# Reordering of the Vector engine's steps in the first layer's pair pipeline: one-hot building, hot sums and window accumulation

A Trainium2 kernel in raw Bass, reviewed for correctness before it was run.

## The reference

~~~python
import numpy as np
import jax
import jax.numpy as jnp
def _softmax(x, axis=-1):
    return jax.nn.softmax(x, axis=axis)
def _gelu(x):
    return jax.nn.gelu(x, approximate=True)
def _silu(x):
    return jax.nn.silu(x)
def _sigmoid(x):
    return jax.nn.sigmoid(x)
def _layernorm(x, axis=-1, eps=1e-05):
    m = jnp.mean(x, axis=axis, keepdims=True)
    v = jnp.var(x, axis=axis, keepdims=True)
    return (x - m) / jnp.sqrt(v + eps)
def _scatter_add(tgt, idx, src, axis=0):
    return tgt.at[idx].add(src)
def _segment_sum(src, seg, n):
    return jax.ops.segment_sum(src, seg, n)
kernel_name = 'mk_gnn_preln_d2_gnn_r8_4cfd62'
def setup_inputs(seed: int=0):
    np.random.seed(seed)
    _w = jnp.asarray
    def _rec_inputs():
        import jax
        import jax.numpy as jnp
        _gk = jax.random.key(seed)
        x = -0.0003713 + 1 * jax.random.normal(jax.random.fold_in(_gk, 1), (6250, 128), jnp.float32)
        src = jax.random.randint(jax.random.fold_in(_gk, 2), (200000,), 0, 6250, jnp.int32)
        dst = jnp.minimum((6250 * jax.random.uniform(jax.random.fold_in(_gk, 3), (200000,)) ** 2.0).astype(jnp.int32), 49999)
        _o = jnp.argsort(dst, stable=True)
        src = src[_o]
        dst = dst[_o]
        edge_attr_64 = 0.000102155 + 1.00015 * jax.random.normal(jax.random.fold_in(_gk, 11), (200000, 64), jnp.float32)
        edge_weight = jax.random.uniform(jax.random.fold_in(_gk, 13), (200000,), jnp.float32, 0.0, 0.999999)
        return (x, src, dst, edge_attr_64, edge_weight)
    x, src, dst, edge_attr_64, edge_weight = _rec_inputs()
    def _L0_gnn_setup():
        import jax, jax.numpy as jnp
        import numpy as np
        N_NODES = 12500
        N_EDGES = 62500
        IN_CH = 128
        EDGE_CH = 64
        def _glorot(key, shape):
            fan_in, fan_out = (shape[0], shape[1])
            lim = (6.0 / (fan_in + fan_out)) ** 0.5
            return jax.random.uniform(key, shape, jnp.float32, -lim, lim)
        key = jax.random.key(seed)
        ks = jax.random.split(key, 14)
        x = jax.random.normal(ks[0], (N_NODES, IN_CH), jnp.float32)
        edge_index = jax.random.randint(ks[1], (2, N_EDGES), 0, N_NODES, jnp.int64)
        edge_attr = jax.random.normal(ks[2], (N_EDGES, EDGE_CH), jnp.float32)
        timestamps = jax.random.uniform(ks[3], (N_EDGES,), jnp.float32)
        We1 = _glorot(ks[4], (EDGE_CH, 2 * EDGE_CH))
        be1 = jnp.zeros((2 * EDGE_CH,), jnp.float32)
        We2 = _glorot(ks[5], (2 * EDGE_CH, IN_CH))
        be2 = jnp.zeros((IN_CH,), jnp.float32)
        Wt = _glorot(ks[6], (1, IN_CH))
        bt = jnp.zeros((IN_CH,), jnp.float32)
        Wn1 = _glorot(ks[7], (2 * IN_CH, IN_CH))
        bn1 = jnp.zeros((IN_CH,), jnp.float32)
        Wn2 = _glorot(ks[8], (IN_CH, IN_CH))
        bn2 = jnp.zeros((IN_CH,), jnp.float32)
        return {'x': x, 'edge_index': edge_index, 'edge_attr': edge_attr, 'timestamps': timestamps, 'We1': We1, 'be1': be1, 'We2': We2, 'be2': be2, 'Wt': Wt, 'bt': bt, 'Wn1': Wn1, 'bn1': bn1, 'Wn2': Wn2, 'bn2': bn2}
    _L0_gnn_all = _L0_gnn_setup()
    _L0_gnn_in = {k: v for k, v in _L0_gnn_all.items() if k in ('We1', 'be1', 'We2', 'be2', 'Wt', 'bt', 'Wn1', 'bn1', 'Wn2', 'bn2')}
    del _L0_gnn_all
    def _L1_gnn_setup():
        import jax, jax.numpy as jnp
        import numpy as np
        N_NODES = 6250
        key = jax.random.key(seed)
        ks = jax.random.split(key, 5)
        d_in, d_out = (128, 128)
        x = jax.random.normal(ks[0], (N_NODES, d_in), dtype=jnp.float32)
        edge_index = jax.random.randint(ks[1], (2, 100000), 0, N_NODES, dtype=jnp.int64)
        W1 = jax.random.normal(ks[2], (d_in, d_out), dtype=jnp.float32) * (1.0 / np.sqrt(d_in))
        b1 = jnp.zeros((d_out,), dtype=jnp.float32)
        W2 = jax.random.normal(ks[3], (d_out, d_out), dtype=jnp.float32) * (1.0 / np.sqrt(d_out))
        b2 = jnp.zeros((d_out,), dtype=jnp.float32)
        return {'x': x, 'edge_index': edge_index, 'W1': W1, 'b1': b1, 'W2': W2, 'b2': b2}
    _L1_gnn_all = _L1_gnn_setup()
    _L1_gnn_in = {k: v for k, v in _L1_gnn_all.items() if k in ('W1', 'b1', 'W2', 'b2')}
    del _L1_gnn_all
    return {'x': x, 'src': src, 'dst': dst, 'edge_attr_64': edge_attr_64, 'edge_weight': edge_weight, 'L0_gnn_We1': _L0_gnn_in['We1'], 'L0_gnn_be1': _L0_gnn_in['be1'], 'L0_gnn_We2': _L0_gnn_in['We2'], 'L0_gnn_be2': _L0_gnn_in['be2'], 'L0_gnn_Wt': _L0_gnn_in['Wt'], 'L0_gnn_bt': _L0_gnn_in['bt'], 'L0_gnn_Wn1': _L0_gnn_in['Wn1'], 'L0_gnn_bn1': _L0_gnn_in['bn1'], 'L0_gnn_Wn2': _L0_gnn_in['Wn2'], 'L0_gnn_bn2': _L0_gnn_in['bn2'], 'L1_gnn_W1': _L1_gnn_in['W1'], 'L1_gnn_b1': _L1_gnn_in['b1'], 'L1_gnn_W2': _L1_gnn_in['W2'], 'L1_gnn_b2': _L1_gnn_in['b2']}
def reference(x, src, dst, edge_attr_64, edge_weight, L0_gnn_We1, L0_gnn_be1, L0_gnn_We2, L0_gnn_be2, L0_gnn_Wt, L0_gnn_bt, L0_gnn_Wn1, L0_gnn_bn1, L0_gnn_Wn2, L0_gnn_bn2, L1_gnn_W1, L1_gnn_b1, L1_gnn_W2, L1_gnn_b2):
    import jax
    import jax.numpy as jnp
    def _L0_gnn_ref(x, edge_index, edge_attr, timestamps, We1, be1, We2, be2, Wt, bt, Wn1, bn1, Wn2, bn2):
        import jax, jax.numpy as jnp
        import numpy as np
        N_NODES = 12500
        N_EDGES = 62500
        IN_CH = 128
        EDGE_CH = 64
        def _glorot(key, shape):
            fan_in, fan_out = (shape[0], shape[1])
            lim = (6.0 / (fan_in + fan_out)) ** 0.5
            return jax.random.uniform(key, shape, jnp.float32, -lim, lim)
        ts = timestamps[:, None]
        ef = jax.nn.relu(edge_attr @ We1 + be1) @ We2 + be2
        tw = jax.nn.sigmoid(ts @ Wt + bt)
        ef = ef * tw
        row, col = (edge_index[0], edge_index[1])
        combined = jnp.concatenate([x[row], ef], axis=1)
        msg = jax.nn.relu(combined @ Wn1 + bn1) @ Wn2 + bn2
        out = jax.ops.segment_sum(msg, col, num_segments=x.shape[0])
        return out + x
    def _L1_gnn_ref(x, edge_index, W1, b1, W2, b2):
        import jax, jax.numpy as jnp
        import numpy as np
        N_NODES = 6250
        src, dst = (edge_index[0], edge_index[1])
        agg = jax.ops.segment_sum(x[src], dst, num_segments=x.shape[0])
        h = x + agg
        h = jax.nn.relu(h @ W1 + b1)
        h = h @ W2 + b2
        return jax.nn.relu(h)
    edge_index = jnp.stack([src, dst])
    h = jnp.maximum(_layernorm(x, axis=-1), 0.0)
    x = x + _L0_gnn_ref(h, edge_index, edge_attr_64, edge_weight, L0_gnn_We1, L0_gnn_be1, L0_gnn_We2, L0_gnn_be2, L0_gnn_Wt, L0_gnn_bt, L0_gnn_Wn1, L0_gnn_bn1, L0_gnn_Wn2, L0_gnn_bn2)
    h = jnp.maximum(_layernorm(x, axis=-1), 0.0)
    x = x + _L1_gnn_ref(h, edge_index, L1_gnn_W1, L1_gnn_b1, L1_gnn_W2, L1_gnn_b2)
    return x
_drawn_inputs = setup_inputs
def setup_inputs(seed=0):
    import zlib
    import numpy as np
    out = dict(_drawn_inputs(seed))
    spreads = {'L0_gnn_be1': (0.0, 0.1),
     'L0_gnn_be2': (0.0, 0.1),
     'L0_gnn_bt': (0.0, 0.65),
     'L0_gnn_bn1': (0.0, 0.1),
     'L0_gnn_bn2': (0.0, 0.1),
     'L1_gnn_b1': (0.0, 2.0),
     'L1_gnn_b2': (0.0, 2.0)}
    factors = {'edge_weight': 45.774, 'L0_gnn_Wt': 7.198}
    for name, (base, spread) in spreads.items():
        noise = np.random.default_rng([zlib.crc32(name.encode()), seed]).standard_normal(out[name].shape)
        drawn = base * np.exp(spread * noise) if base else spread * noise
        out[name] = jnp.asarray(drawn.astype(out[name].dtype))
    for name, factor in factors.items():
        out[name] = (out[name] * factor).astype(out[name].dtype)
    return out
~~~

## The kernel before

This version passed the check below.

Parts that the change does not touch are left out, as marked.

~~~python
from contextlib import ExitStack
import concourse.bass as bass
from concourse import mybir
F32 = mybir.dt.float32
F32R = mybir.dt.float32r
BF16 = mybir.dt.bfloat16
F16 = mybir.dt.float16
I32 = mybir.dt.int32
ALU = mybir.AluOpType
ACT = mybir.ActivationFunctionType
AX = mybir.AxisListType
P = 128
D = 128
K_EDGE = 64
N_NODES = 6250
N_EDGES = 200000
EPS = 1e-5
NT = -(-N_NODES // P)
GT = 7
NG = NT // GT
N_PAD = NT * P
assert NG * GT == NT
TB = 4
BLK = TB * P
RING = 4
NPAIR = -(-N_EDGES // (2 * BLK * RING)) * RING
NBODY = NPAIR // RING
NB = 2 * NPAIR
NTILE = NB * TB
E_PAD = NTILE * P
W_LOG2 = 6
W = 1 << W_LOG2
ACC = N_PAD + W
NBP = 98
NBJ = NB // NBP
assert NBP * NBJ == NB
MAX_SWEEPS = N_PAD // W + 1
FULL_TILES = N_EDGES // P
TAIL = N_EDGES % P
assert TAIL in (0, 32, 64, 96)
CW = 10
TP = NT + NT % 2
CK = CW * TP
VTS = (6, 6, 4, 4)
VT1 = 4
VH = max(VTS) // 2
VH1 = VT1 // 2
CB = 12
LC = NBODY - 1
NW0 = RING * LC
NLB = NW0 // CB
NSTEP = NLB // 2
LBODY = 2 * NSTEP - 1
NWIN = NW0 + CB * NSTEP
NWG = 3
NH = NWIN // NWG
CSUM = CW * NT
C_NODES = NWIN * CW
assert NLB * CB == NW0 and 2 * NSTEP == NLB and NWG * NH == NWIN and NH <= P and CK <= 512 and LBODY + 1 < NBODY
assert len(VTS) == RING
ROUND = 1.5 * 2.0 ** 23
VISIT = 2048
MAX_VISITS = -(-NTILE // min(min(VTS), VT1))
assert all(v % 2 == 0 for v in VTS + (VT1,)) and NTILE < VISIT and VISIT * (NTILE + 1) < 2 ** 24
SLOTS = ((), (), (0, 1, 2), (3, 4, 5), (6, 7), (), (8, 9), (10, 11))
assert sum(SLOTS, ()) == tuple(range(CB))
NP3 = 3
def gnn_program(nc, x, ea, ew, src, src_tiles, dst_tiles, dst_blocks, We1, be1, We2, be2, Wt, bt, Wn1, bn1, Wn2, bn2,
                W1, b1, W2, b2, out):
    ctx = ExitStack()
    with ctx:
        def sb(name, shape, dt=F32):
            return ctx.enter_context(nc.sbuf_tensor(name, shape, dt))
        def sem(name):
            return ctx.enter_context(nc.semaphore(name))
        def dram(name, shape, dt=F32):
            return nc.dram_tensor(name, shape, dt, kind="Internal").ap()
# ... lines 78 to 109 left out
        EC = E_PAD // P
        CROW = CB * CW
        VP = max(max(VTS), VT1)
# ... lines 113 to 124 left out
        KEYS = 2 * (NTILE + VP)
# ... lines 126 to 162 left out
        RROW = RING * 2 * TB * D
# ... lines 164 to 186 left out
        BANK = 512
        ps = ctx.enter_context(nc.psum_tensor("ps", [P, 8 * BANK], F32))
# ... lines 189 to 281 left out
        N_PARAMS = 16
# ... lines 283 to 291 left out
        def early_group(b, u):
            return b + (u * LC - 1) if u else LC - b
        def load_sums(engine, at):
            engine.dma_start(stored_sums.rearrange("p i a n -> p i (a n)"),
# ... lines 296 to 474 left out
        def _(act):
# ... lines 476 to 499 left out
            def message(n, m):
                act.wait_ge(pre_made, n + 2)
                v = msg[:, m, :, :, :].rearrange("p q t d -> p (q t d)")
                act.activation(v, v, ACT.Relu).then_inc(msg_made, 2)
            def pair_step(b, u, since):
                n = b * (2 * RING) + 2 * u
                hidden(n, since == 0)
                weight(b, u)
                if since >= 2:
                    message(n - 4, u % 2)
            def pass_entries():
# ... lines 511 to 525 left out
            def sweep(s, counted):
# ... lines 527 to 530 left out
                if counted:
                    for b in range(1, NBODY):
                        for u in range(RING):
                            pair_step(b, u, RING)
                            store_counts(b, u)
                else:
                    with act.Fori(1, NBODY) as b:
                        for u in range(RING):
# ... lines 539 to 594 left out
        def _(pe):
# ... lines 596 to 670 left out
            def count_early(b, u):
                count_edges(early_group(b, u), b * RING + (u - RING + 1), p_c0, hot_src0, hot_key0, VTS[u], VH)
            def pair_step(b, u, since, window=None):
                n = b * (2 * RING) + 2 * u
                hidden_products(b, u, n, since == 0)
                if since >= 2:
                    message_products(n - 4, u % 2, since == 2)
                if since >= 3:
                    aggregate(n - 6, (u + 1) % 2, since == 3)
                if window:
                    count_early(*window)
                edge_products(n, since == 0)
            def sweep(s, counted):
                for u in range(RING):
# ... lines 685 to 687 left out
                if counted:
                    for b in range(1, NBODY):
                        for u in range(RING):
                            pair_step(b, u, RING, (b, u))
                else:
                    with pe.Fori(1, NBODY) as b:
                        for u in range(RING):
# ... lines 695 to 783 left out
                    pe.wait_ge(hid2_made, m + 1)
                    if m >= 2:
                        pe.wait_ge(out_made, m - 1)
                    for u in range(GT):
                        i = pe.matmul(p_prod[m % 2][:, u, :], stages[m % 2][:, u, :], w2[:, :], start=True, stop=True)
                    i.then_inc(out_mm, 1)
        @block.vector
        def _(dve):
            step = [0]
            def chain(instruction):
                step[0] += 1
                return instruction.then_inc(dve_chain, 1)
            def settle():
                dve.wait_ge(dve_chain, step[0])
            chain(dve.memset(stats[:, :, :], 0.0))
            dve.wait_ge(dst_loaded, 16)
            by_tile = dst_b.rearrange("p j (t c) -> p j t c", t=TB)
            chain(dve.tensor_reduce(tleast[:, :, :], by_tile, AX.X, ALU.min))
            chain(dve.tensor_reduce(tgreat[:, :, :], by_tile, AX.X, ALU.max))
            settle()
            chain(dve.tensor_reduce(least[:, :], tleast[:, :, :], AX.X, ALU.min))
            dve.tensor_reduce(great[:, :], tgreat[:, :, :], AX.X, ALU.max).then_inc(base_made, 2)
            def layer_norm_scales(which):
                m_even, s_even, m_odd, s_odd = (stats[:, :, i] for i in (1, 2, 4, 5))
                chain(dve.tensor_tensor(mean[:, :], m_even, m_odd, ALU.add))
                chain(dve.tensor_tensor(half[:, :], m_even, m_odd, ALU.subtract))
                chain(dve.tensor_tensor(var[:, :], s_even, s_odd, ALU.add))
                settle()
                chain(dve.tensor_scalar(mean[:, :], mean[:, :], 0.5, None, ALU.mult))
                chain(dve.tensor_scalar(half[:, :], half[:, :], 0.5, None, ALU.mult))
                settle()
                chain(dve.tensor_tensor(half[:, :], half[:, :], half[:, :], ALU.mult))
                settle()
                chain(dve.scalar_tensor_tensor(out=var[:, :], in0=var[:, :], scalar=1.0 / D, in1=half[:, :],
                                               op0=ALU.mult, op1=ALU.add))
                settle()
                dve.tensor_scalar(var[:, :], var[:, :], EPS, None, ALU.add).then_inc(var_made, 1)
                dve.wait_ge(root_made, which)
                chain(dve.reciprocal(rstd[:, :], var[:, :]))
                settle()
                dve.scalar_tensor_tensor(out=shift[:, :], in0=mean[:, :], scalar=-1.0, in1=rstd[:, :],
                                         op0=ALU.mult, op1=ALU.mult).then_inc(stats_made, 1)
            for g in range(NG):
                dve.wait_ge(x_loaded[g], 16)
                for t in range(g * GT, (g + 1) * GT):
                    i = dve.bn_stats(stats[:, t, :], xs[:, t, :])
            chain(i)
            settle()
            layer_norm_scales(1)
            dve.wait_ge(base_loaded, 32)
            dve.wait_ge(consts_made, 10)
            chain(dve.tensor_tensor(span_row, great_all[0:1, :], base_all[0:1, :], ALU.subtract))
            chain(dve.tensor_scalar(cand_row, great_all[0:1, :], float(C_NODES), 1024.0, ALU.is_lt, ALU.mult))
            settle()
            chain(dve.tensor_tensor(cand_row, cand_row, blk_up[0:1, :], ALU.add))
            chain(dve.tensor_reduce(params[:, 0:1], span_row, AX.X, ALU.max))
            settle()
            chain(dve.tensor_scalar(cand_row, cand_row, 1.0, None, ALU.subtract))
            chain(dve.tensor_scalar(params[:, 0:1], params[:, 0:1], W_LOG2, None, ALU.logical_shift_right))
            settle()
            chain(dve.tensor_reduce(params[:, 1:2], cand_row, AX.X, ALU.min))
            chain(dve.tensor_scalar(params[:, 0:1], params[:, 0:1], 1, None, ALU.add))
            settle()
            chain(dve.tensor_scalar(params[:, 1:2], params[:, 1:2], 3, None, ALU.logical_shift_right))
            settle()
            chain(dve.tensor_scalar(params[:, 1:2], params[:, 1:2], NBODY - LBODY - 1, None, ALU.min))
            settle()
            chain(dve.tensor_scalar(params[:, 3:4], params[:, 1:2], -1, NBODY, ALU.mult, ALU.add))
            settle()
            dve.tensor_tensor(params[:, 2:3], params[:, 3:4], params[:, 0:1], ALU.mult).then_inc(sweeps_made, 1)
            dve.wait_ge(params_loaded, 16 * N_PARAMS)
            bn1_g = bn1_r[:, :].rearrange("p (a d) -> p a d", a=1).to_broadcast([P, GT, D])
            for g in range(NG + 1):
                if g < NG:
                    x_g = xs[:, g * GT:(g + 1) * GT, :]
                    dve.wait_ge(normed, g + 1)
                    dve.tensor_tensor(x_g, x_g, stages[g % 2], ALU.add).then_inc(xh_made, 1)
                    dve.wait_ge(turned, g + 1)
                    if g >= 2:
                        dve.wait_ge(prod_made, g - 1)
                    dve.tensor_copy(stages2[g % 2], p_turn[g % 2]).then_inc(stage2_made, 1)
                m = g - 1
                if m >= 0:
                    dve.wait_ge(prod_made, m + 1)
                    dve.tensor_tensor(nodes[:, m * GT:(m + 1) * GT, :], p_prod[m % 2], bn1_g, ALU.add)\
                       .then_inc(nodes_made, 1)
            dve.wait_ge(sweeps_made, 1)
            sweeps, start, total, bodies = load_params(dve)
            dve.wait_ge(nodes_made, NG)
            chain(dve.tensor_copy(p_iota, iota_s[:, :]))
            def first_windows():
                chain(dve.tensor_copy(base_now[:, :], base_all[0:1, :]))
                chain(dve.tensor_tensor(rel[:, :].rearrange("p (n t) -> p n t", t=TB),
                                        dst_t[:, :].rearrange("p (n t) -> p n t", t=TB),
                                        base_all[:, :].rearrange("p (n a) -> p n a", a=1).to_broadcast([P, NB, TB]),
                                        ALU.subtract))
                settle()
                chain(dve.memset(rel[:, FULL_TILES + (TAIL > 0):NTILE], -float(2 * N_PAD)))
                if TAIL:
                    chain(dve.memset(rel[TAIL:P, FULL_TILES:FULL_TILES + 1], -float(2 * N_PAD)))
                settle()
            def next_windows(done, n):
                dve.tensor_scalar(rel[:, :], rel[:, :], float(W), None, ALU.subtract).then_inc(done, 1)
                dve.tensor_scalar(base_now[:, :], base_now[:, :], W, N_PAD, ALU.add, ALU.min).then_inc(done, 1)
                dve.wait_ge(done, n * 2 + 2)
                dve.sem_inc(windows_moved, 1)
            iota_t, iota1_t = (p_iota.rearrange("p (a w) -> p a w", a=1).to_broadcast([P, n, W]) for n in (2 * TB, TB))
            def one_hot(to, iota, b, u, q):
                at = b * (RING * 2 * TB) + (2 * u + q) * TB
                r = rel[:, bass.ds(at, TB)].rearrange("p (t a) -> p t a", a=1).to_broadcast([P, TB, W])
                return dve.tensor_tensor(to[:, q, :, :], iota, r, ALU.is_equal)
            dve.wait_ge(dst_tiles_loaded, 16)
            first_windows()
            dve.wait_ge(acc_zeroed, 1)
            chain(dve.memset(p_agg, 0.0))
            def window_base(blk):
                return dve.value_load(base_now[0:1, bass.ds(blk, 1)], min_val=0, max_val=N_PAD)
            def add_sums(total, blk, pairs):
                starts = [window_base(blk + q) for q in (0, 1)]
                dve.wait_ge(agg_mm, pairs)
                for q, at in enumerate(starts):
                    to = acc[:, :, bass.ds(at, W)]
                    dve.wait_ge(acc_added, total + q)
                    dve.tensor_tensor(to, p_agg[:, q, :, :], to, ALU.add).then_inc(acc_added, 1)
            def messages(n, s, b, u):
                dve.wait_ge(pre_mm, n + 2)
                for q in (0, 1):
                    dve.wait_ge(gathered[u][q], (s * NBODY + b) * (16 * TB) + 16 * TB)
                dve.tensor_tensor(msg[:, u % 2, :, :, :].rearrange("p q t d -> p (q t d)"), p_pre2,
                                  rows[:, u, :, :, :].rearrange("p q t d -> p (q t d)"), ALU.add).then_inc(pre_made, 2)
            def pair_hots0(b, u):
                at = b * (RING * 2 * TB) + 2 * u * TB
                r = rel[:, bass.ds(at, 2 * TB)].rearrange("p (t a) -> p t a", a=1).to_broadcast([P, 2 * TB, W])
                dve.tensor_tensor(hot[:, u % 2, :, :, :].rearrange("p q t w -> p (q t) w"), iota_t, r, ALU.is_equal)\
                   .then_inc(hot_made, 2)
            def sum_hots(n, m):
                dve.wait_ge(hot_made, n + 2)
                with nc.allow_low_precision("sums of four zeros and ones"):
                    dve.tensor_reduce(hot_sum[:, m, :, :], hot[:, m, :, :, :].rearrange("p q t w -> p q w t"), AX.X, ALU.add)\
                       .then_inc(hot_summed, 2)
            def weigh(n, u):
                dve.wait_ge(ef_mm, n + 2)
                dve.wait_ge(tw_made, n + 2)
                dve.scalar_tensor_tensor(out=efs[u % 2][:, :, :].rearrange("p q c -> p (q c)"), in0=p_ef2, scalar=be2_c,
                                         in1=tw[:, u, :, :].rearrange("p q c -> p (q c)"), op0=ALU.add, op1=ALU.mult)\
                   .then_inc(ef_made, 2)
            seen = dve.alloc_register("seen")
            dve.reg_mov(seen, 0)
            iota_v = iota_b[:, :].rearrange("p (a c) -> p a c", a=1)
            def window_entry(win, tiles):
                entry = dve.value_load(win_row[0:1, bass.ds(win, 1)], min_val=0, max_val=VISIT * (NTILE + 1) - 1)
                first = entry % VISIT
                visits = nc.s_assert_within((entry // VISIT + (tiles - 1)) // tiles, 1, MAX_VISITS,
                                            skip_runtime_bounds_check_because="the entry's form")
                return win, first, visits
            def window_hots(entry, hots, keys, src_b, key, tiles, half):
                win, first, visits = entry
                with dve.Fori(0, visits) as v:
                    at = nc.s_assert_within(first + v * tiles, 0, NTILE - 1,
                                            skip_runtime_bounds_check_because="the last visit begins at a tile")
                    made = dve.snap(seen, min_val=0, max_val=NWIN * MAX_VISITS * 2)
                    n = tiles // 2
                    for h in (0, 1):
                        dve.wait_ge(c_hot_free, made + (h + 1))
                        half_src = src_b[:, h * n:NTILE + VP][:, bass.ds(at, n)].rearrange("p (t a) -> p t a", a=1)
                        dve.tensor_tensor(hots[:, h * half:h * half + n, :], iota_v.to_broadcast([P, n, P]),
                                          half_src.to_broadcast([P, n, P]), ALU.is_equal)
                        for t in range(n):
                            m = dve.tensor_scalar(keys[:, h * half + t, :], iota_k[:, :], win_off[:, bass.ds(win, 1)],
                                                  key[:, h * n + t:NTILE + VP][:, bass.ds(at, 1)],
                                                  ALU.add, ALU.is_equal)
                        m.then_inc(c_hot, 1)
                    dve.reg_add(seen, seen, 2)
            def edge_keys():
                dve.wait_ge(src_loaded, 16)
                src_b, key = src_b0[:, 0:NTILE], key0[:, 0:NTILE]
                chain(dve.tensor_scalar(src_b, src_i, 1.0 / NT, 0.5 / NT - 0.5, ALU.mult, ALU.add))
                settle()
                chain(dve.tensor_scalar(src_b, src_b, ROUND, None, ALU.add))
                settle()
                chain(dve.tensor_scalar(src_b, src_b, ROUND, None, ALU.subtract))
                settle()
                chain(dve.scalar_tensor_tensor(out=src_t, in0=src_b, scalar=-float(NT), in1=src_i,
                                               op0=ALU.mult, op1=ALU.add))
                settle()
                chain(dve.scalar_tensor_tensor(out=key, in0=dst_t[:, :], scalar=float(TP), in1=src_t,
                                               op0=ALU.mult, op1=ALU.add))
                settle()
                chain(dve.memset(key0[:, FULL_TILES + (TAIL > 0):NTILE + VP], -1.0))
                chain(dve.memset(src_b0[:, NTILE:NTILE + VP], 0.0))
                if TAIL:
                    chain(dve.memset(key[TAIL:P, FULL_TILES:FULL_TILES + 1], -1.0))
                settle()
            def pair_step(s, b, u, since, counted=False):
                blk = b * (2 * RING) + 2 * u
                n = s * NB + blk
                if counted:
                    window_hots(window_entry(early_group(b, u), VTS[u]), hot_src0, hot_key0, src_b0, key0, VTS[u], VH)
                if since >= 2:
                    messages(n - 4, s, b if u >= 2 else b - 1, (u - 2) % RING)
                if since >= 3:
                    add_sums(n - 6, blk - 6, s * NPAIR + b * RING + (u - 2))
                if since >= 2:
                    pair_hots0(b if u >= 2 else b - 1, (u - 2) % RING)
                    sum_hots(n - 4, u % 2)
                weigh(n, u)
            def window_entries(h):
                w = slice(0, NH)
                low, high, first, last, n = (win_n[w, i:i + 1] for i in range(5))
                chain(dve.tensor_scalar(low, win_low[w, :], float(h * NH * CW), None, ALU.add))
                chain(dve.tensor_scalar(high, win_low[w, :], float(h * NH * CW + CW - 1), None, ALU.add))
                settle()
                chain(dve.tensor_scalar(meets[w, :], tleast_all[w, :], high, None, ALU.is_le))
                settle()
                chain(dve.scalar_tensor_tensor(out=meets[w, :], in0=tgreat_all[w, :], scalar=low, in1=meets[w, :],
                                               op0=ALU.is_ge, op1=ALU.mult))
                settle()
                chain(dve.scalar_tensor_tensor(out=firsts[w, :], in0=tile_up[w, :], scalar=-float(NTILE + 1), in1=meets[w, :],
                                               op0=ALU.add, op1=ALU.mult))
                settle()
                chain(dve.tensor_reduce(first, firsts[w, :], AX.X, ALU.min))
                chain(dve.tensor_tensor(meets[w, :], meets[w, :], tile_up[w, :], ALU.mult))
                settle()
                chain(dve.tensor_reduce(last, meets[w, :], AX.X, ALU.max))
                chain(dve.tensor_scalar(first, first, float(NTILE), None, ALU.add))
                settle()
                chain(dve.tensor_scalar(first, first, float(NTILE - 1), None, ALU.min))
                settle()
                chain(dve.tensor_tensor(n, last, first, ALU.subtract))
                settle()
                chain(dve.tensor_scalar(n, n, 1.0, float(VISIT), ALU.max, ALU.mult))
                settle()
                dve.tensor_tensor(win_i[w, h:h + 1], n, first, ALU.add).then_inc(win_made, 1)
            def sweep(s, counted):
                for u in range(RING):
                    pair_step(s, 0, u, u)
                    if counted and u < NWG:
                        window_entries(u)
                    if counted and u == NWG:
                        edge_keys()
                        dve.wait_ge(win_loaded, 16)
                if counted:
                    for b in range(1, NBODY):
                        for u in range(RING):
                            pair_step(s, b, u, RING, True)
                else:
                    with dve.Fori(1, NBODY) as b:
                        for u in range(RING):
                            pair_step(s, b, u, RING)
                messages(s * NB + (NB - 4), s, NBODY - 1, RING - 2)
                add_sums(s * NB + (NB - 6), NB - 6, s * NPAIR + (NPAIR - 2))
                pair_hots0(NBODY - 1, RING - 2)
                sum_hots(s * NB + (NB - 4), 0)
                messages(s * NB + (NB - 2), s, NBODY - 1, RING - 1)
                add_sums(s * NB + (NB - 4), NB - 4, s * NPAIR + (NPAIR - 1))
                pair_hots0(NBODY - 1, RING - 1)
                sum_hots(s * NB + (NB - 2), 1)
                add_sums(s * NB + (NB - 2), NB - 2, s * NPAIR + NPAIR)
                dve.wait_ge(acc_added, s * NB + NB)
            dve.wait_ge(tile_ends_loaded, 32)
            dve.wait_ge(tile_up_made, 1)
            dve.sem_inc(c_hot_free, 2)
            sweep(0, True)
            with dve.If(sweeps > 1):
                with dve.Fori(1, sweeps) as s:
                    next_windows(rel_made, s - 1)
                    sweep(s, False)
            dve.wait_ge(counts_moved, 16)
            def add_bias(g):
                for t in range(g * GT, (g + 1) * GT):
                    i = dve.scalar_tensor_tensor(out=xs[:, t, :], in0=bn2_r[:, :], scalar=count_n[:, t:t + 1],
                                                 in1=xs[:, t, :], op0=ALU.mult, op1=ALU.add)
                i.then_inc(x1_chain, 1)
            add_bias(0)
            for g in range(NG):
                x_g = xs[:, g * GT:(g + 1) * GT, :]
                dve.wait_ge(upd_mm, g + 1)
                dve.wait_ge(x1_chain, g + 1)
                dve.tensor_tensor(x_g, x_g, p_prod[g % 2], ALU.add).then_inc(x1_made, 1)
                if g < NG - 1:
                    add_bias(g + 1)
                dve.wait_ge(x1_made, g + 1)
                for t in range(g * GT, (g + 1) * GT):
                    i = dve.bn_stats(stats[:, t, :], xs[:, t, :])
                i.then_inc(x1_stats, 1)
            dve.wait_ge(x1_stats, NG)
            layer_norm_scales(2)
            first_windows()
            for g in range(NG):
                dve.wait_ge(parts_first, g + 1)
                if g:
                    dve.wait_ge(parts_made, g)
                dve.tensor_tensor(left, nodes[:, g * GT:(g + 1) * GT, :], parts[:, g % 2, :, 0, :], ALU.subtract)\
                   .then_inc(left_made, 1)
                dve.wait_ge(turned1, g + 1)
                dve.tensor_copy(acc_group(g), p_turn[g % 2]).then_inc(acc1_made, 1)
                dve.wait_ge(parts_second, g + 1)
                dve.tensor_tensor(parts[:, g % 2, :, 2, :], left, parts[:, g % 2, :, 1, :], ALU.subtract)\
                   .then_inc(parts_made, 1)
            chain(dve.tensor_scalar(dense_edges, dst_t[:, :], float(C_NODES), -float(2 * N_PAD), ALU.is_lt, ALU.mult))
            settle()
            chain(dve.tensor_tensor(rel[:, :], rel[:, :], dense_edges, ALU.add))
            chain(dve.tensor_copy(p_iota, iota_s[:, :]))
            settle()
            dve.wait_ge(acc1_made, NG)
            def add_sums1(starts, added, total, pairs):
                dve.wait_ge(rows_added, added)
                dve.wait_ge(slot1_free, pairs + RING)
                for q, at in enumerate(starts):
                    to = acc[:, 0, bass.ds(at, W)]
                    dve.wait_ge(acc1_added, total + q)
                    dve.tensor_tensor(to, p_agg[:, q, 0, :], to, ALU.add).then_inc(acc1_added, 1)
            def pair_hots(b, u):
                for q in (0, 1):
                    one_hot(hot1, iota1_t, b, u, q).then_inc(hot1_made, 1)
            def pair_bases(b, u):
                return [window_base(b * (2 * RING) + 2 * u + q) for q in (0, 1)]
            def pair_sums(starts, n, u, added):
                add_sums1(starts, added, n * (2 * RING) + 2 * u, n * RING + u + 1)
            dve.wait_ge(keys_moved, 1)
            for i in (0, 1):
                dve.wait_ge(c_stored[i], 16 + 16 * (NW0 // 2))
            dve.sem_inc(rows_added, 1)
            def add_rows(p_rows, done, at, blocks):
                dve.wait_ge(rows_done, done + 1)
                dve.wait_ge(acc1_added, blocks)
                to = acc[:, 0, bass.ds(at, CROW)]
                dve.tensor_tensor(to, p_rows, to, ALU.add).then_inc(rows_added, 1)
            def add_stored(l, done, blocks):
                add_rows(p_stored, done, l * CROW, blocks)
            def add_own(k, done, blocks):
                add_rows(p_own, done, k * CROW + NLB * CROW, blocks)
            def slot(k, b, u, windows, added):
                at = body_at(start, b)
                pair_hots(at, u)
                starts = pair_bases(at, u)
                for i in windows:
                    window_hots(window_entry(k * CB + (NW0 + i), VT1), hot_src1, hot_key1, src_b1, key1, VT1, VH1)
                pair_sums(starts, b, u, added)
            for u in range(RING):
                slot(0, 0, u, range(4 * u - 4, 4 * u) if u else (), 1 if u < 2 else 2)
                if u == 1:
                    add_stored(0, 0, 4)
            with dve.Fori(1, NSTEP) as k:
                for t in range(2 * RING):
                    b = k * 2 + (t // RING - 1)
                    slot(k, b, t % RING, SLOTS[t], k * 3 + (-1, 0, 1, 1, 2, 2, 2, 2)[t])
                    blocks = b * (2 * RING) + (2 * (t % RING) + 2)
                    if t == 0:
                        add_stored(k * 2 - 1, k * 3 - 2, blocks)
                    if t == 1:
                        add_own(k - 1, k * 3 - 1, blocks)
                    if t == 3:
                        add_stored(k * 2, k * 3, blocks)
            add_stored(NLB - 1, 3 * NSTEP - 2, LBODY * 2 * RING)
            dve.wait_ge(rows_added, 3 * NSTEP)
            add_own(NSTEP - 1, 3 * NSTEP - 1, LBODY * 2 * RING)
            with dve.Fori(LBODY, bodies) as b:
                for u in range(RING):
                    pair_hots(body_at(start, b), u)
                    pair_sums(pair_bases(body_at(start, b), u), b, u, 3 * NSTEP + 1)
            with dve.If(sweeps > 1):
                body = dve.alloc_register("body")
                dve.reg_mov(body, bodies)
                with dve.Fori(1, sweeps) as s:
                    done = dve.snap(body, min_val=0, max_val=MAX_SWEEPS * NBODY)
                    dve.wait_ge(acc1_added, done * (2 * RING))
                    next_windows(rel1_made, s - 1)
                    with dve.Fori(0, bodies) as b:
                        done = dve.snap(body, min_val=0, max_val=MAX_SWEEPS * NBODY)
                        for u in range(RING):
                            pair_hots(body_at(start, b), u)
                            pair_sums(pair_bases(body_at(start, b), u), done, u, 3 * NSTEP + 1)
                        dve.reg_add(body, body, 1)
            b2_g = b2_r[:, :].rearrange("p (a d) -> p a d", a=1).to_broadcast([P, GT, D])
            for g in range(NG):
                x_g, y = xs[:, g * GT:(g + 1) * GT, :], stages2[g % 2]
                dve.wait_ge(out_mm, g + 1)
                dve.tensor_tensor(y, p_prod[g % 2], b2_g, ALU.add).then_inc(out_chain, 1)
                dve.wait_ge(out_chain, g + 1)
                dve.scalar_tensor_tensor(out=x_g, in0=y, scalar=0.0, in1=x_g, op0=ALU.max, op1=ALU.add)\
                   .then_inc(out_made, 1)
def kernel(x, src, dst, edge_attr_64, edge_weight, **w):
    import numpy as np
    import concourse.bacc as bacc
    from concourse.bass_utils import run_bass_kernel_spmd
    x, src, dst, ea, ew = (np.asarray(a) for a in (x, src, dst, edge_attr_64, edge_weight))
    extra = E_PAD - N_EDGES
    src = np.pad(src, (0, extra))
    dst = np.pad(dst, (0, extra), mode="edge")
    ea = np.pad(ea, ((0, extra), (0, 0)))
    arrays = {
        "x": np.pad(x, ((0, N_PAD - N_NODES), (0, 0))).reshape(P, NT * D),
        "ea": ea.reshape(NPAIR, 2, BLK, K_EDGE).transpose(0, 1, 3, 2).reshape(NPAIR, P, BLK),
        "ew": np.pad(ew, (0, extra)).reshape(P, E_PAD // P),
        "src": src.reshape(NPAIR, 2 * TB, P).transpose(0, 2, 1),
        "src_tiles": src.reshape(NTILE, P).T,
        "dst_tiles": dst.reshape(NTILE, P).T,
        "dst_blocks": dst.reshape(NBP, NBJ, BLK),
    }
    names = {"We1": "L0_gnn_We1", "be1": "L0_gnn_be1", "We2": "L0_gnn_We2", "be2": "L0_gnn_be2", "Wt": "L0_gnn_Wt",
             "bt": "L0_gnn_bt", "Wn1": "L0_gnn_Wn1", "bn1": "L0_gnn_bn1", "Wn2": "L0_gnn_Wn2", "bn2": "L0_gnn_bn2",
             "W1": "L1_gnn_W1", "b1": "L1_gnn_b1", "W2": "L1_gnn_W2", "b2": "L1_gnn_b2"}
    for short, name in names.items():
        arrays[short] = np.asarray(w[name])
    arrays = {k: np.ascontiguousarray(a) for k, a in arrays.items()}
    nc = bacc.Bacc("TRN2", target_bir_lowering=False, num_devices=1)
    args = {k: nc.dram_tensor(f"in_{k}", a.shape, mybir.dt.from_np(a.dtype), kind="ExternalInput").ap()
            for k, a in arrays.items()}
    out = nc.dram_tensor("out", (P, NT * D), F32, kind="ExternalOutput").ap()
# ... lines 1194 to 1197 left out
~~~

## The change

In the first layer, each Vector `pair_step` adds gathered rows to the message products, accumulates an older pair's window sums, and builds the one-hots of a newer pair. The change builds those one-hots and their sums directly after `messages`, ahead of `add_sums`. The Vector engine then has useful work while the TensorEngine finishes the aggregate that `add_sums` waits for, and the next aggregate finds its operands ready sooner. No buffer, count or semaphore is added.

~~~diff
--- before.py
+++ after.py
@@ -980,13 +980,12 @@
                 if counted:
                     window_hots(window_entry(early_group(b, u), VTS[u]), hot_src0, hot_key0, src_b0, key0, VTS[u], VH)
                 if since >= 2:
                     messages(n - 4, s, b if u >= 2 else b - 1, (u - 2) % RING)
+                    pair_hots0(b if u >= 2 else b - 1, (u - 2) % RING)
+                    sum_hots(n - 4, u % 2)
                 if since >= 3:
                     add_sums(n - 6, blk - 6, s * NPAIR + b * RING + (u - 2))
-                if since >= 2:
-                    pair_hots0(b if u >= 2 else b - 1, (u - 2) % RING)
-                    sum_hots(n - 4, u % 2)
                 weigh(n, u)
             def window_entries(h):
                 w = slice(0, NH)
                 low, high, first, last, n = (win_n[w, i:i + 1] for i in range(5))
~~~

## The check

The check is the build for the chip, then a run in the instruction-level simulator with its race detector on. The run must end, and the outputs must be finite and agree with the reference within bounds. The ways it can end:

A. it passes
B. a data race: two accesses to the same memory (SBUF, PSUM or DRAM) that nothing orders, a PSUM bank conflict among them
C. a semaphore race: a wait that different increments can meet, or an increment or clear that is not ordered with a wait and can change what the wait sees
D. deadlock or hang: instructions wait on each other for ever, whether the build finds the cycle, the simulator stops, or the run times out
E. NaN or inf turns up in an output or on the way
F. wrong values: finite, but they differ from the reference by more than the check allows
G. a read of memory that was never written or still holds another tile's data, or an access out of bounds
H. the build refuses the kernel: no space, an operand or instruction that the hardware rules do not allow, or a check of the builder such as low-precision accumulation
I. the chip stops the program with an error

## The review, before the run

Let g be the global pair index of a step. After the change the Vector engine runs `messages(g-2)`, `pair_hots0(g-2)`, `sum_hots(g-2)`, `add_sums(g-3)`, `weigh(g)`. The TensorEngine runs `hidden_products(g)`, `message_products(g-2)`, `aggregate(g-3)`, the window count, then `edge_products(g)`.

**`hot` and `hot_sum` reuse.** Both have two halves, so pair g-2 overwrites pair g-4. The previous step's `add_sums(g-4)` executed `dve.wait_ge(agg_mm, pairs)` with pairs = g-3, which covers aggregates 0 to g-4. At b=1, u=0, pair 2 overwrites pair 0. The wait at b=0, u=3 was `agg_mm >= 1`, so pair 0 is finished. `messages` already wrote `msg[:, u % 2]` from this earlier position in the passing version. Safe, assuming `agg_mm` sits on the last aggregate matmul.

**Same-engine order.** `sum_hots` waits `hot_made >= n + 2` before it reads `hot`. Its read of pair g-4 is ordered before the new write through the aggregate and `agg_mm`. Safe.

**Counts.** `hot_made`, `hot_summed`, `acc_added` and `agg_mm` get the same increments in the same sequence. The tail of `sweep` keeps the old order with the same totals. Safe.

**Deadlock.** `aggregate(g-3)` needs the hots of g-3, the message of g-3 and `acc_added` from g-4. All come from step g-1 or earlier of the Vector and Scalar engines. `pair_hots0` has no new wait. `window_hots` stays first in the step. No cycle found.

**Values, shapes, dtypes.** Arguments are unchanged. `rel` only changes between sweeps. Nothing new is read before it is written.

**PSUM bank of `p_iota`.** This place deserves the least trust. `pair_hots0` compares `iota_t` with `rel`, and `iota_t` is a broadcast of `p_iota`, which is in PSUM. Every call is therefore a Vector read of that bank, and the question is who writes the bank meanwhile.

The layout lines are not shown, but the columns can be counted against 8 banks of 512 fp32:
- `p_pre2` holds q·t·d = 2·4·128 = 1024 columns, two banks.
- `p_ef2` holds two blocks of 512, two banks.
- The hidden products of a pair are two blocks of 512, presumably two banks.
- `p_c0` holds CK = 10·50 = 500 columns, nearly one bank.
- `p_agg` holds two blocks by (apparently) two planes by 64 = 256 columns, half a bank.

That fills eight banks. The 64 columns of `p_iota` do not fit beside `p_c0` (564 > 512), so the only natural room is beside `p_agg`. The second `tensor_copy(p_iota, ...)` before layer two fits this, since transposes and products use the whole of PSUM in between.

If the bank is shared, the old order protected it. `add_sums(g-3)` waited for `aggregate(g-3)` before the hots were read from `p_iota`, and `aggregate(g-2)` cannot start until those hots exist. Layer two has the same form, because `pair_hots` follows the previous pair's `pair_sums`.

In the new order the last relevant wait before the `p_iota` read is `pre_mm` for pair g-2. The TensorEngine raises it before it issues `aggregate(g-3)`. That aggregate does not wait for the hots of g-2. Nothing orders its write of `p_agg` against the Vector read of `p_iota`. The first case is b=0, u=3: hots of pair 1 against the aggregate of pair 0. `window_hots` does not help, because its first visit waits only on count matmuls of earlier windows.

The PSUM page of the Trainium skill says that a TensorEngine write and a Vector access in one bank and quadrant collide even at disjoint columns. Both accesses cover all 128 partitions. The roughly 1 µs add in `messages` may often hide the overlap in time, but it gives no ordering.

What remains open is the hidden placement of `p_iota`. If it lies in a bank that no matmul writes during layer one, the change is clean.

Chances: A 0.30, B 0.61, C 0.02, D 0.02, E 0.01, F 0.02, G 0.01, H 0.005, I 0.005.
Forecast: B.

## The result

The version failed with a data race.

~~~text
PsumBankConflict: PSUM bank conflict (core 0): DVE READ(ps) and the earlier PE WRITE(ps) both use PSUM bank 7, partitions 0-31, and nothing orders them: the earlier instruction is PE instruction #137 and engine DVE is only synchronized with PE instructions through #128. Two engines may not access one 2048-byte PSUM bank within the same 32-partition quadrant at the same time, reads included and whether or not their bytes overlap (here partitions 0-0 on PE and 0-127 on DVE): the bank is one single-ported RAM per partition and the hardware does not arbitrate. On trn2 the NEFF runs to completion and NRT reports TRAINIUM_NC_ERROR_TYPE_PSUM_COLLISION (NRT_EXEC_COMPLETED_WITH_ERR, code 1004), a colliding read can return corrupted data and a colliding Activation or DVE write is mostly dropped; measured for every pairing of a PE write, an Activation read or write and a DVE read or write in one block, clean across quadrants and across banks. Order the two with a semaphore wait, or put them on different banks. (neuron-cc's scheduler fences such pairs, in a pass concourse does not run; Tile serializes the accesses to each PSUM bank.)
Prior Instruction I-10711 :  PE Matmult wait:S[hot_summed]>=2 out=[dt.float32@ps_set+3648:[[4096, 1], [128, 2], [1, 64]]] in=[dt.float32r@hot_sum_set:[[256, 128], [1, 128]], dt.float32r@ones_set:[[1, 128], [1, 1]]] start_tensor_calc=True stop_tensor_calc=True tile_size=(128, 32) tile_position=(0, 0)  update:S[agg_mm]++1
Current Instruction I-26831 : DVE TensorTensor out=[dt.float32r@hot_set+512:[[1024, 128], [1, 512]]] in=[dt.float32@ps_set+3840:[[4096, 128], [0, 8], [1, 64]], dt.float32@rel_set+8:[[1568, 128], [1, 8], [0, 64]]] op=AluOpType.is_equal  update:S[hot_made]+=2
~~~

## The repair

A later version passed the same check. Against the failing version:

~~~diff
--- before.py
+++ after.py
@@ -881,19 +881,20 @@
                 chain(dve.memset(rel[:, FULL_TILES + (TAIL > 0):NTILE], -float(2 * N_PAD)))
                 if TAIL:
                     chain(dve.memset(rel[TAIL:P, FULL_TILES:FULL_TILES + 1], -float(2 * N_PAD)))
                 settle()
             def next_windows(done, n):
                 dve.tensor_scalar(rel[:, :], rel[:, :], float(W), None, ALU.subtract).then_inc(done, 1)
                 dve.tensor_scalar(base_now[:, :], base_now[:, :], W, N_PAD, ALU.add, ALU.min).then_inc(done, 1)
                 dve.wait_ge(done, n * 2 + 2)
                 dve.sem_inc(windows_moved, 1)
-            iota_t, iota1_t = (p_iota.rearrange("p (a w) -> p a w", a=1).to_broadcast([P, n, W]) for n in (2 * TB, TB))
+            iota_t, iota1_t = (i.rearrange("p (a w) -> p a w", a=1).to_broadcast([P, n, W])
+                               for i, n in ((iota_s[:, :], 2 * TB), (p_iota, TB)))
             def one_hot(to, iota, b, u, q):
                 at = b * (RING * 2 * TB) + (2 * u + q) * TB
                 r = rel[:, bass.ds(at, TB)].rearrange("p (t a) -> p t a", a=1).to_broadcast([P, TB, W])
                 return dve.tensor_tensor(to[:, q, :, :], iota, r, ALU.is_equal)
             dve.wait_ge(dst_tiles_loaded, 16)
             first_windows()
             dve.wait_ge(acc_zeroed, 1)
             chain(dve.memset(p_agg, 0.0))
             def window_base(blk):
~~~

## Why

The change moves `pair_hots0` ahead of `add_sums` in the Vector engine's `pair_step`. `pair_hots0` does more than write `hot`: it reads `iota_t`, a broadcast of `p_iota`, and `p_iota` is in PSUM.

The addresses show where. The matmul writes `ps_set+3648` with a step of 128 between two runs of 64. The Vector read starts at `ps_set+3840` with 64 columns. A bank is 512 fp32 columns, so bank 7 covers 3584 to 4095 and holds both. The bytes are disjoint, but the bank is the same. The matmul covers only partition 0 and the read covers 0-127, so they meet in quadrant 0-31.

The trip can be counted. The read has `rel_set+8`, and `at = b * (RING * 2 * TB) + 2 * u * TB` gives 8 for b=0, u=1. It also writes `hot_set+512`, the second half of `hot`. These are the hots of pair 1, built in the step b=0, u=3 of the first sweep. The matmul waits for `hot_summed` at 2 and raises `agg_mm`, so it belongs to the aggregate of pair 0.

In that step the TensorEngine runs `message_products` for pair 1 and then `aggregate` for pair 0. The Vector engine passes `dve.wait_ge(pre_mm, n + 2)` in `messages`, which covers only the former, and then reads `p_iota`. The aggregate of pair 0 does not wait for the hots of pair 1: the reported matmul waits for `hot_summed` at 2, which the sums of pair 0 already give. Nothing orders the two.

In the old order `add_sums` ran first. Its `dve.wait_ge(agg_mm, pairs)`, with pairs = 1 here, put the read after the aggregate. The next aggregate then needed the hots just built. That wait existed for `p_agg` but also kept `p_iota` safe.

The repair changes only the generator for `iota_t` and `iota1_t`. `iota_t` now comes from `iota_s[:, :]` in SBUF, so `pair_hots0` no longer touches bank 7. This is a cure: one of the two PSUM accesses is gone, and the values are the same because `p_iota` is a copy of `iota_s`. `iota1_t` keeps `p_iota`. Its readers in layer two were not reordered, and that half of the edit only preserves the old behaviour. The new step order stays and passes. Putting `add_sums` back first also passes, as the version before shows, but gives up the reordering.

The evidence does not settle which matmul is #128, since the TensorEngine lines are left out. That it is the last message product of pair 1 fits the waits. The cost of reading both inputs from SBUF is not shown either.

## On a chip

Yes, whenever the two accesses overlap in time: the run would finish with status 1004, and the Vector engine could read corrupted iota values and build wrong one-hots. This rests on the Trainium skill's page "PSUM — Partial Sum Buffer", which reports measured collisions even at disjoint columns of one bank and quadrant. Whether they would overlap in a given run is not shown.

## The review in hindsight

The review was right, including the pair and the trip. Two steps decided it. It treated `pair_hots0` as a PSUM reader through `iota_t`, not only as a writer of `hot`. It also asked which wait the old order had placed before that read, and found `agg_mm` replaced by `pre_mm`.

The column count put `p_iota` beside `p_agg` without the layout lines. The tool's 3648 and 3840 confirm that they share bank 7.

One claim needs a qualifier: "Both accesses cover all 128 partitions." The reported matmul, which waits for `hot_summed`, writes partition 0 only. The aggregate's other matmuls are left out; `add_sums` reads `p_agg` on all partitions, so the claim may well hold for them. The conclusion holds either way, because the conflict is judged by bank and 32-partition quadrant.

## What to carry to other kernels

When steps on one engine are reordered, list every PSUM operand of the moved instruction, constants included. For each one, find the wait that previously stood between it and the other engine's use of that bank. A wait meant for one tensor may be the only thing protecting a neighbour in the same 2 KiB bank. Two engines need an order per bank and quadrant, even when their columns are disjoint and even when both only read. A constant that is read often can be kept in SBUF, which removes this PSUM conflict; the other operands of the new order still have to be checked.
